# A change to a kernel

A Trainium2 kernel in raw Bass. Each change is traced through the code before it is run; then its result is given, and at the end why.

## The inputs

From the reference program:

~~~python
kernel_name = 'mk_seq_postln_d1_jaxref_r8_ae1b4d'
_drawn_inputs = setup_inputs
def setup_inputs(seed: int=0):
    np.random.seed(seed)
    _w = jnp.asarray
    def _L0_attn_setup():
        import jax, jax.numpy as jnp
        import numpy as np
        D_MODEL = 256
        H = 16
        D_K = D_MODEL // H
        key = jax.random.key(seed)
        ks = jax.random.split(key, 9)
        b, n, d = (2, 256, D_MODEL)
        s = 1.0 / np.sqrt(d)
        return {'x': jax.random.normal(ks[0], (b, n, d), jnp.float32), 'Wq': jax.random.normal(ks[1], (d, d), jnp.float32) * s, 'bq': jax.random.normal(ks[2], (d,), jnp.float32) * 0.01, 'Wk': jax.random.normal(ks[3], (d, d), jnp.float32) * s, 'bk': jax.random.normal(ks[4], (d,), jnp.float32) * 0.01, 'Wv': jax.random.normal(ks[5], (d, d), jnp.float32) * s, 'bv': jax.random.normal(ks[6], (d,), jnp.float32) * 0.01, 'Wo': jax.random.normal(ks[7], (d, d), jnp.float32) * s, 'bo': jax.random.normal(ks[8], (d,), jnp.float32) * 0.01}
    _L0_attn_in = _L0_attn_setup()
    def _L0_ffn_setup():
        import jax, jax.numpy as jnp
        import numpy as np
        B, S, H = (1, 128, 256)
        F = 128
        E = 16
        K = 2
        NS = 1
        ROUTE_SCALE = 1.0
        key = jax.random.key(seed)
        ks = jax.random.split(key, 8)
        def w(k, shape, fan_in):
            return jax.random.normal(k, shape, jnp.float32) * fan_in ** (-0.5)
        return {'hidden_states': jax.random.normal(ks[0], (B, S, H), jnp.float32), 'gate_w': w(ks[1], (H, E), H), 'expert_bias': jnp.zeros((E,), jnp.float32), 'shared_gate_w': w(ks[2], (H, F * NS), H), 'shared_up_w': w(ks[3], (H, F * NS), H), 'shared_down_w': w(ks[4], (F * NS, H), F * NS), 'experts_gate_up': w(ks[5], (E, H, 2 * F), H), 'experts_down': w(ks[6], (E, F, H), F)}
    _L0_ffn_in = _L0_ffn_setup()
    _d = {'L0_attn_x': _L0_attn_in['x'], 'L0_attn_Wq': _L0_attn_in['Wq'], 'L0_attn_bq': _L0_attn_in['bq'], 'L0_attn_Wk': _L0_attn_in['Wk'], 'L0_attn_bk': _L0_attn_in['bk'], 'L0_attn_Wv': _L0_attn_in['Wv'], 'L0_attn_bv': _L0_attn_in['bv'], 'L0_attn_Wo': _L0_attn_in['Wo'], 'L0_attn_bo': _L0_attn_in['bo'], 'L0_ffn_gate_w': _L0_ffn_in['gate_w'], 'L0_ffn_expert_bias': _L0_ffn_in['expert_bias'], 'L0_ffn_shared_gate_w': _L0_ffn_in['shared_gate_w'], 'L0_ffn_shared_up_w': _L0_ffn_in['shared_up_w'], 'L0_ffn_shared_down_w': _L0_ffn_in['shared_down_w'], 'L0_ffn_experts_gate_up': _L0_ffn_in['experts_gate_up'], 'L0_ffn_experts_down': _L0_ffn_in['experts_down']}
    _x0 = _d['L0_attn_x']
    _d['L0_attn_x'] = jax.random.normal(jax.random.fold_in(jax.random.key(seed), 1), (4, 1024, 256), dtype=_x0.dtype)
    del _x0
    return _d
def setup_inputs(seed=0):
    import zlib
    import numpy as np
    out = dict(_drawn_inputs(seed))
    spreads = {'L0_ffn_expert_bias': (0.0, 0.1)}
    factors = {'L0_attn_bq': 8.0, 'L0_attn_bk': 8.0}
    for name, (base, spread) in spreads.items():
        noise = np.random.default_rng([zlib.crc32(name.encode()), seed]).standard_normal(out[name].shape)
        drawn = base * np.exp(spread * noise) if base else spread * noise
        out[name] = jnp.asarray(drawn.astype(out[name].dtype))
    for name, factor in factors.items():
        out[name] = (out[name] * factor).astype(out[name].dtype)
    return out
~~~

## The kernel

This version passes the check below. Parts that the changes do not touch are left out, as marked.

~~~python
from contextlib import ExitStack
import numpy as np
import concourse.bass as bass
from concourse import mybir
F32 = mybir.dt.float32
BF16 = mybir.dt.bfloat16
I32 = mybir.dt.int32
U32 = mybir.dt.uint32
ALU = mybir.AluOpType
ACT = mybir.ActivationFunctionType
AX = mybir.AxisListType
CONSTANTS = 7
P = 128
B, N, D = 4, 1024, 256
H, DK = 16, 16
DC = D // P
GH = 4
# ... lines 18 to 20 left out
CH = 512
HALVES = N // CH
CT = CH // P
NT = N // P
TILES = B * NT
E, F, TOPK = 16, 128, 2
EPS = 1e-5
NEG = -1e30
PRODUCTS = [(0, 0), (0, 1), (1, 0), (0, 2), (2, 0), (1, 1)]
KS = len(PRODUCTS) * DK
KM = KS + 3
# ... lines 32 to 44 left out
RING = [4, 5, 7]
# ... lines 46 to 54 left out
    order, n, done, spent = [], 0, 0, 0
# ... lines 56 to 74 left out
RING_USERS = [item for item in ORDER if item[0] in ("max", "turn_max", "turn_out")]
# ... lines 76 to 82 left out
def ring_before(item, first, last, second=False):
    at = RING_USERS.index(item) - len(RING)
# ... lines 85 to 98 left out
def early_share(c, g):
    slot = (c - (2 * B - EARLY_CHUNKS)) * 6 + g
    if slot < 0:
# ... lines 102 to 121 stand in the diff
    eng.wait_ge(sem, value)
# ... lines 123 to 125 left out
def staggered(eng, stages, count, base=0, turns=None, until=None, beside=None):
    lag = max(b for b, _ in stages)
    def turn(t, k2, r):
        for behind, stage in stages:
            if isinstance(t, int) and not base <= t - behind < base + count:
                continue
            stage(t - behind, k2 + (r - behind) // 2, (r - behind) % 2)
    low, high = turns or (base, base + count + lag)
    start = max(base + lag + 2, low)
    start += start % 2
    end = min(base + count, high, until or high) // 2 * 2
    if start >= end:
# ... lines 138 to 143 stand in the diff
            turn(2 * j + 1, j, 1)
    for t in range(end, high):
        turn(t, t // 2, t % 2)
        if beside is not None:
            beside(t)
def build(nc, x, xT, Wq, bq, Wk, bk, Wv, bv, Wo, bo, gate_w, expert_bias, sg_w, su_w, sd_w, gu_w, down_w, out):
    with ExitStack() as ctx:
        def sb(name, shape, dt):
            return ctx.enter_context(nc.sbuf_tensor(name, shape, dt))
        def sem(name):
            return ctx.enter_context(nc.semaphore(name))
# ... lines 155 to 161 stand in the diff
        wv = sb("wv", [P, DC, D], F32)
        wo = sb("wo", [P, DC, D], F32)
# ... lines 164 to 174 left out
        ident_b = sb("ident_b", [P, P], BF16)
        mask_b = sb("mask_b", [P, P], BF16)
# ... lines 177 to 183 stand in the diff
        y_rows_all = v_home[:, :].rearrange("p (t d) -> p t d", d=ROW)
        y_all = y_rows_all[:, :, 0:D]
# ... lines 186 to 192 left out
        def piece(at, *dims):
            n = int(np.prod(dims))
            v = work[:, at:at + n]
            if len(dims) == 2:
                v = v.rearrange("p (a b) -> p a b", b=dims[1])
            if len(dims) == 3:
                v = v.rearrange("p (a b c) -> p a b c", b=dims[1], c=dims[2])
            return v
# ... lines 201 to 227 left out
        vg = [held.enter_context(nc.sbuf_tensor(f"vg{r}", [P, NT, GH, 32], F32)) for r in range(2)]
# ... lines 229 to 304 left out
        with ExitStack() as c1:
# ... lines 306 to 325 left out
                def store(c, b, half):
                    for t in range(4):
                        sp.wait_ge(lo_ready, c * 4 + t + 1)
                        sp.dma_start(
                            qk_parts[t // 2, :, bass.ds(b * D + (t % 2) * P, P), half * CH:(half + 1) * CH]
                            .rearrange("r p t -> p r t"), parts[t]).then_inc(stored[t], 16)
# ... lines 332 to 342 left out
            def _(pool):
# ... lines 344 to 357 left out
                pool.affine_select(out=wide_mask[:, CH - P:], in_=wide_mask[:, CH - P:], compare_op=ALU.is_ge, fill=NEG,
                                   base=0, pattern=[[-1, P]], channel_multiplier=1).then_inc(const_ready, 1)
                pool.affine_select(out=before_b[:, :], in_=before_b[:, :], compare_op=ALU.is_ge, fill=1.0, base=0,
                                   pattern=[[-1, P]], channel_multiplier=1).then_inc(const_ready, 1)
                for r in range(2):
# ... lines 363 to 369 stand in the diff
                        pool.wait_ge(mid_ready, c * 4 + t + 1)
                        pool.tensor_tensor(parts[t][:, 2, :], rest[t], parts[t][:, 1, :],
                                           ALU.subtract).then_inc(lo_ready, 1)
# ... lines 373 to 460 left out
                def project(c, b, half):
                    pe.wait_ge(xt_loaded[half], 16 * b + 16)
                    for t in range(4):
                        if isinstance(c, int) and c == 0 and t % 2 == 0:
                            pe.wait_ge(wqk_loaded[t // 2], 16)
                        wait_count(pe, rest_ready[t], c)
                        for h in range(DC):
                            mm = pe.matmul(ps[:, t, :], wqk[:, t // 2, h, (t % 2) * P:(t % 2 + 1) * P],
                                           xt[half][:, h, :], start=(h == 0), stop=(h == DC - 1))
                        mm.then_inc(proj_ready[t], 1)
                        if isinstance(c, int):
                            early(c, t)
                    for i in range(2):
                        if isinstance(c, int) and c == 0 and i == 0:
                            pe.wait_ge(wv_loaded, 16)
                        wait_count(pe, v_copied[i], c)
                        for j in range(2):
                            tt = 2 * i + j
                            for h in range(DC):
                                mm = pe.matmul(ps[:, 4 + i, j * D:(j + 1) * D],
                                               xt[half][:, h, tt * P:(tt + 1) * P], wv[:, h, :],
                                               start=(h == 0), stop=(h == DC - 1))
                        mm.then_inc(v_ready[i], 1)
                        if isinstance(c, int):
                            early(c, 4 + i)
                staggered(pe, [(0, project)], CHUNKS, until=CHUNKS - 4)
        with ExitStack() as c2:
# ... lines 488 to 490 left out
            SCORE_BANK, OUT_BANK = 0, 6
            blank_ready = sem("blank_ready")
            blank_stored = sem("blank_stored")
# ... lines 494 to 503 left out
            def _(sp):
                def step(i, r, more=True, load=True):
                    load_max(sp, i, r, 1)
                    if more:
                        if load:
                            wait_count(sp, pv_done, NU * i)
                            load_stacks(sp, i + 2, (r + 2) % STACKS)
                        load_max(sp, i + 1, (r + 1) % STACKS, 0)
                step(0, 0)
# ... lines 513 to 525 stand in the diff
                pool.memset(blank, 0.0).then_inc(blank_ready, 1)
                pool.wait_ge(blank_ready, 1)
                pool.iota(blank[:, :, D:ROW].bitcast(I32), [[P, TRASHES], [0, ROW - D]], base=TRASH,
                          channel_multiplier=1).then_inc(blank_ready, 1)
# ... lines 530 to 684 left out
        scores_all = sb("scores_all", [P, TILES, E], F32)
# ... lines 686 to 692 stand in the diff
            attnT = [piece(2048 + 1024 * r, DC, CH) for r in range(2)]
            xr = [piece(at, CT, D) for at in (0, 1024, 4096, 5120)]
# ... lines 695 to 699 left out
            enl = small("enl", [P, CT, E])
            biased = small("biased", [P, CT, E])
# ... lines 702 to 725 stand in the diff
            hx = [piece(2576 + 256 * r, 2, F) for r in range(2)]
            hxT = [piece(3088 + 256 * r, 2, P) for r in range(2)]
            home = small("home", [P, 2 * PAIRS], U32)
            zg = [piece(3600 + 512 * r, TOPK, D) for r in range(ZSLOTS)]
# ... lines 730 to 736 stand in the diff
            shift2 = [moments2[c][:, :, 0] for c in range(CHUNKS)]
# ... lines 738 to 753 left out
            route_step = sem("route_step")
            picked = sem("picked")
            counted = sem("counted")
            counts_used = sem("counts_used")
            chain = sem("chain")
            rows_ready = sem("rows_ready")
            blocks_ready = sem("blocks_ready")
# ... lines 761 to 781 left out
            gathered = [sem(f"gathered{r}") for r in range(ZSLOTS)]
# ... lines 783 to 785 left out
            moments2_ready = sem("moments2_ready")
# ... lines 787 to 807 stand in the diff
                for c in range(CHUNKS):
                    r = c % len(xr)
                    wait_count(sp, res_ready, c - len(xr) + 1)
                    sp.dma_start(xr[r], x_v[:, c * CT:(c + 1) * CT, :]).then_inc(x_loaded[r], 16)
                sp.dma_start(wgu[:, :, :, :].rearrange("p e c n -> p (e c) n"),
                             gu_w.rearrange("e (c p) n -> p (e c) n", p=P)).then_inc(wgu_loaded, 16)
# ... lines 814 to 848 stand in the diff
            def _(pool):
# ... lines 850 to 854 left out
                def deviation(c):
# ... lines 856 to 860 left out
                    pool.tensor_tensor(rstd[r][:, :], rstd[r][:, :], minus_half[:, :], ALU.pow).then_inc(rstd_step, 1)
                    pool.wait_ge(rstd_step, 3 * c + 3)
                    pool.tensor_tensor(shift[r], shift[r], rstd[r][:, :], ALU.mult).then_inc(rstd_ready, 1)
                def write_ids(j, low, high):
# ... lines 865 to 876 stand in the diff
                        in_=y_rows_all[:, t, :], in_offset=None).then_inc(scattered[g][j][q], 16)
                def send_home(n):
                    pool.wait_ge(home_ready, n + 1)
                    pool.wait_ge(z_copied, n + 1)
                    for k in range(2):
# ... lines 882 to 901 stand in the diff
                for c in range(CHUNKS):
                    deviation(c)
# ... lines 904 to 923 stand in the diff
                    act.wait_ge(aT_ready, c + 1)
                    wait_count(act, wo_ready, 2 * c - 2)
                    act.activation(attnT[c % 2], ps[:, 0:2, :], ACT.Copy).then_inc(aT_copied, 1)
                def norm(c):
                    r = c % 2
                    act.wait_ge(rstd_ready, c + 1)
                    for t in range(CT):
                        act.activation(y_all[:, c * CT + t, :], res[r][:, t, :], ACT.Identity,
                                       scale=rstd[r][:, t:t + 1], bias=shift[r][:, t:t + 1]).then_inc(y_saved, 1)
# ... lines 933 to 970 left out
                copy_y(CHUNKS - 1)
                gate(1, 0, 1)
# ... lines 973 to 987 stand in the diff
                    r = c % 2
                    wait_count(dve, y_saved, CT * (c - 1))
                    for i in range(2):
                        dve.wait_ge(xb_ready, CT * c + 2 * i + 2)
                        dve.wait_ge(wo_ready, 2 * c + i + 1)
                        ins = dve.tensor_tensor(res[r][:, 2 * i:2 * i + 2, :],
                                                ps[:, 2 + i, :].rearrange("p (t d) -> p t d", d=D),
                                                xr[c % len(xr)][:, 2 * i:2 * i + 2, :], ALU.add)
                    ins.then_inc(res_ready, 1)
                    dve.wait_ge(res_ready, c + 1)
                    for t in range(CT):
                        dve.bn_stats(stats[:, t, :], res[r][:, t, :]).then_inc(stats_ready, 1)
                    dve.wait_ge(stats_ready, CT * c + CT)
                    for t in range(CT):
                        dve.bn_aggr(moments[r][:, t, :], stats[:, t, :]).then_inc(moments_ready, 1)
                def route(c):
# ... lines 1004 to 1019 left out
                    dve.tensor_copy(chosen[:, :, tiles].rearrange("p j t -> p t j"), top_at[:, :, 0:TOPK])\
                        .then_inc(route_step, 1)
                links = [0]
                def link(ins):
                    links[0] += 1
# ... lines 1025 to 1060 stand in the diff
                    link(dve.tensor_copy(cnt[1], cnt[0]))
                    a, s = 1, 1
                    while s < E:
                        dve.tensor_copy(cnt[a + 1][:, 0:s], cnt[a][:, 0:s]).then_inc(chain, 1)
                        links[0] += 1
                        link(dve.tensor_tensor(cnt[a + 1][:, s:E], cnt[a][:, s:E], cnt[a][:, 0:E - s], ALU.add))
# ... lines 1067 to 1091 stand in the diff
                    dve.tensor_tensor(gact[c % 2], gact[c % 2], ps[:, 4 * (c % 2) + 1, :], ALU.mult)\
                        .then_inc(hid_ready, 1)
                def shared_add(c):
                    for i in range(2):
                        dve.wait_ge(down_ready, 2 * c + i + 1)
                        dve.wait_ge(y_saved, CT * (c + 1))
                        tiles = slice(c * CT + 2 * i, c * CT + 2 * i + 2)
# ... lines 1099 to 1114 left out
                def combine(u):
                    c, t = u // CT, u % CT
                    z, a = zg[u % ZSLOTS], acc[c]
                    dve.wait_ge(gathered[u % ZSLOTS], 16 * (u // ZSLOTS + 1))
                    dve.scalar_tensor_tensor(a[:, t, :], z[:, 0, :], weight[:, 0, u:u + 1], sh_all[:, u, :],
                                             ALU.mult, ALU.add).then_inc(first_added, 1)
                    dve.wait_ge(first_added, u + 1)
                    dve.scalar_tensor_tensor(a[:, t, :], z[:, 1, :], weight[:, 1, u:u + 1], a[:, t, :],
                                             ALU.mult, ALU.add).then_inc(both_added, 1)
                    dve.wait_ge(both_added, u + 1)
# ... lines 1125 to 1153 stand in the diff
                shared_hidden(1)
# ... lines 1155 to 1161 left out
                shared_hidden(3)
# ... lines 1163 to 1172 stand in the diff
                shared_hidden(7)
                shared_add(6)
                block_experts(1, ends)
# ... lines 1176 to 1185 stand in the diff
                    b, half = divmod(c, HALVES)
                    wait_count(pe, aT_copied, c)
                    for h in range(DC):
                        groups = slice(b * GROUPS + h * GROUPS // DC, b * GROUPS + (h + 1) * GROUPS // DC)
                        for t in range(CT):
                            mm = pe.transpose(ps[:, h, t * P:(t + 1) * P],
# ... lines 1192 to 1194 left out
                def project(c):
                    pe.wait_ge(aT_copied, c + 1)
                    wait_count(pe, res_ready, c)
                    for i in range(2):
                        for t in (2 * i, 2 * i + 1):
                            for h in range(DC):
                                mm = pe.matmul(ps[:, 2 + i, (t % 2) * D:(t % 2 + 1) * D],
                                               attnT[c % 2][:, h, t * P:(t + 1) * P], wo[:, h, :],
                                               start=(h == 0), stop=(h == DC - 1))
                        mm.then_inc(wo_ready, 1)
# ... lines 1205 to 1212 left out
                def logits(c):
                    pe.wait_ge(yT_copied, c + 1)
                    wait_count(pe, enl_ready, c)
                    for t in range(CT):
                        for h in range(DC):
                            mm = pe.matmul(ps[:, 6, t * E:(t + 1) * E],
                                           yT_all[:, h, (c * CT + t) * P:(c * CT + t + 1) * P], gate[:, h, :],
                                           start=(h == 0), stop=(h == DC - 1))
# ... lines 1221 to 1230 stand in the diff
                                             (wsu, 4 * r + 1, up_ready, hid_ready)):
                        wait_count(pe, used, c - 1)
                        for h in range(DC):
                            mm = pe.matmul(ps[:, bank, :], w[:, h, :], yT_all[:, h, bass.ds(c * CH, CH)],
# ... lines 1235 to 1266 left out
                def turn_hidden(n, k2, r):
                    pe.wait_ge(hx_ready, n + 1)
                    wait_count(pe, hxT_copied, n - 1)
                    for k in range(2):
                        mm = pe.transpose(ps[:, 4 + r, k * P:(k + 1) * P], hx[r][:, k, :], ident[:, :])
                    mm.then_inc(hxT_ready, 1)
                def down(n, k2, r):
                    pe.wait_ge(hxT_copied, n + 1)
                    wait_count(pe, z_copied, n - 1)
                    for k in range(2):
                        e = picks["down"][k]
                        mm = pe.matmul(ps[:, 6 + r, D * k:D * (k + 1)], hxT[r][:, k, :],
                                       wdn[:, bass.ds(e, 1), :].squeeze(1), start=True, stop=True)
                    mm.then_inc(z_ready, 1)
# ... lines 1281 to 1290 stand in the diff
                        logits(t - 2)
# ... lines 1292 to 1317 left out
def kernel(**inputs):
# ... lines 1319 to 1332 left out
    for name in _INS:
        a = _np.ascontiguousarray(given[name])
        arrays[f"in_{name}"] = a
        args.append(nc.dram_tensor(f"in_{name}", a.shape, _mybir.dt.from_np(a.dtype), kind="ExternalInput").ap())
    args.append(nc.dram_tensor("out_0", (B, N, D), _mybir.dt.float32, kind="ExternalOutput").ap())
# ... lines 1338 to 1340 left out
~~~

## The check

Each version is built for the chip and then run in the instruction-level simulator with its race detector on. The run must end, and the outputs must be finite and agree with the reference within bounds. A version can fail by a data race, a semaphore race, a deadlock, NaN or inf, wrong values, a read of memory that it has not written, or a refusal by the build. The simulator fills memory that was never written with NaN and refuses most reads of bytes that still belong to an earlier tile.

## Change 1, to the kernel above

~~~diff
--- before.py
+++ after.py
@@ -102,20 +102,32 @@
         return []
     per = len(EARLY) / (6 * EARLY_CHUNKS)
     return list(range(round(slot * per), round((slot + 1) * per)))
-SECTIONS = 2
 CHUNKS = B * HALVES
-SEC_CHUNKS = CHUNKS // SECTIONS
-SEC_TILES = TILES // SECTIONS
-SEC_BLOCKS = SEC_TILES * TOPK + E
-SEC_PAIRS = SEC_BLOCKS // 2
-SEC_ROWS = SEC_BLOCKS * P
-PAIRS = SECTIONS * SEC_PAIRS
+SPLIT = (5, 3)
+SECTIONS = len(SPLIT)
+SEC_TILES = [CT * c for c in SPLIT]
+SEC_BLOCKS = [t * TOPK + E for t in SEC_TILES]
+SEC_PAIRS = [n // 2 for n in SEC_BLOCKS]
+CHUNK_AT, TILE_AT, BLOCK_AT, PAIR_AT = [[sum(of[:g]) for g in range(SECTIONS + 1)]
+                                        for of in (SPLIT, SEC_TILES, SEC_BLOCKS, SEC_PAIRS)]
+MOST_TILES, MOST_BLOCKS = max(SEC_TILES), max(SEC_BLOCKS)
+PAIRS = PAIR_AT[SECTIONS]
 ROW = D + 4
 TRASH = TOPK * TILES * P
 TRASHES = 12
-FILLS = SEC_BLOCKS // TRASHES
 ZSLOTS = 8
 ZS = 6
+def fills():
+    parts = []
+    for g in range(SECTIONS):
+        n = 0
+        while n < SEC_BLOCKS[g]:
+            at = (BLOCK_AT[g] + n) % TRASHES
+            size = min(TRASHES - at, SEC_BLOCKS[g] - n)
+            parts.append((g, n, at, size))
+            n += size
+    return parts
+FILLS = fills()
 def wait_count(eng, sem, value):
     if isinstance(value, int) and value <= 0:
         return
@@ -138,6 +150,8 @@
         start = end = high
     for t in range(low, start):
         turn(t, t // 2, t % 2)
+        if beside is not None:
+            beside(t)
     if start < end:
         with eng.Fori(start // 2, end // 2) as j:
             turn(2 * j, j, 0)
@@ -155,7 +169,7 @@
         def dram(name, shape, dt):
             return nc.dram_tensor(name, shape, dt, kind="Internal").ap()
         qk_parts = dram("qk_parts", (2, 3, B * D, N), BF16)
-        y_sorted = [dram(f"y_sorted{g}", (SEC_ROWS, ROW), F32) for g in range(SECTIONS)]
+        y_sorted = [dram(f"y_sorted{g}", (SEC_BLOCKS[g] * P, ROW), F32) for g in range(SECTIONS)]
         z_back = dram("z_back", (TRASH + TRASHES * P, D), F32)
         ps = ctx.enter_context(nc.psum_tensor("ps", [P, 8, CH], F32))
         wqk = sb("wqk", [P, 2, DC, D], F32)
@@ -177,7 +191,7 @@
         before_b = sb("before_b", [P, P], BF16)
         ones_b = sb("ones_b", [P, P], BF16)
         iota_e = sb("iota_e", [P, E], F32)
-        iota_blk = sb("iota_blk", [P, SEC_BLOCKS], F32)
+        iota_blk = sb("iota_blk", [P, MOST_BLOCKS], F32)
         minus_half = sb("minus_half", [P, CT], F32)
         v_home = sb("v_home", [P, TILES * ROW], F32)
         v_all = v_home[:, 0:STEPS * NT * GW].rearrange("p (a b c) -> p a b c", b=NT, c=GW)
@@ -363,7 +377,7 @@
                     pool.memset(vg[r][:, :, :, DK:32], 1.0).then_inc(ones_ready, 1)
                 pool.iota(iota_e[:, :], [[1, E]], base=0, channel_multiplier=0,
                           allow_small_or_imprecise_dtypes=True).then_inc(const_ready, 1)
-                pool.iota(iota_blk[:, :], [[1, SEC_BLOCKS]], base=0, channel_multiplier=0,
+                pool.iota(iota_blk[:, :], [[1, MOST_BLOCKS]], base=0, channel_multiplier=0,
                           allow_small_or_imprecise_dtypes=True).then_inc(const_ready, 1)
                 def low(c, b, half):
                     for t in range(4):
@@ -513,13 +527,13 @@
                 sp.wait_ge(blank_ready, 2)
                 for i in range(1, 14):
                     step(i, i % STACKS)
-                    g, fill = divmod(i - 1, FILLS)
-                    if g < SECTIONS:
-                        sp.dma_start(y_sorted[g][fill * P * TRASHES:(fill + 1) * P * TRASHES, :]
-                                     .rearrange("(b p) d -> p b d", p=P), blank).then_inc(blank_stored, 16)
+                    if i <= len(FILLS):
+                        g, n, at, size = FILLS[i - 1]
+                        sp.dma_start(y_sorted[g][n * P:(n + size) * P, :]
+                                     .rearrange("(b p) d -> p b d", p=P), blank[:, at:at + size, :]).then_inc(blank_stored, 16)
                 step(14, 14 % STACKS, load=False)
                 step(15, 15 % STACKS, more=False)
-                sp.wait_ge(blank_stored, 16 * SECTIONS * FILLS)
+                sp.wait_ge(blank_stored, 16 * len(FILLS))
             @blk.gpsimd
             def _(pool):
                 pool.memset(vg[2][:, :, :, DK:32], 1.0).then_inc(ones_ready, 1)
@@ -686,7 +700,7 @@
         chosen = sb("chosen", [P, TOPK, TILES], F32)
         weight = sb("weight", [P, TOPK, TILES], F32)
         row_of = sb("row_of", [P, TOPK, TILES], U32)
-        block_expert = sb("block_expert", [P, SECTIONS * SEC_BLOCKS], U32)
+        block_expert = sb("block_expert", [P, BLOCK_AT[SECTIONS]], U32)
         with ExitStack() as c3:
             def small(name, shape, dt=F32):
                 return c3.enter_context(nc.sbuf_tensor(name, shape, dt))
@@ -702,24 +716,24 @@
             top = small("top", [P, CT, 8])
             top_at = small("top_at", [P, CT, 8], U32)
             gact = [wqk[:, r, :, :].rearrange("p c n -> p (c n)") for r in range(2)]
-            TE = SEC_TILES * E
-            def by_tile(words):
-                return words.rearrange("p (t e) -> p t e", e=E)
-            picks_at = wv[:, :, :].rearrange("p c n -> p (c n)")
-            pick = [by_tile(picks_at[:, TE * j:TE * (j + 1)]) for j in range(TOPK)]
+            TE = MOST_TILES * E
+            def by_tile(words, at, g):
+                return words[:, at:at + SEC_TILES[g] * E].rearrange("p (t e) -> p t e", e=E)
+            picks = small("picks", [P, TOPK * TE])
+            pick = [[by_tile(picks, TE * j, g) for j in range(TOPK)] for g in range(SECTIONS)]
             at = 2 * TE
-            sorting = small("sorting", [P, at + SEC_BLOCKS + (2 * TOPK + 1) * SEC_TILES])
-            run = [by_tile(sorting[:, TE * j:TE * (j + 1)]) for j in range(2)]
-            over = piece(4096, SEC_BLOCKS, E)
-            before_blk = sorting[:, at:at + SEC_BLOCKS]
-            at += SEC_BLOCKS
-            row_f, top_s = [sorting[:, at + k * TOPK * SEC_TILES:at + (k + 1) * TOPK * SEC_TILES]
-                            .rearrange("p (j t) -> p j t", j=TOPK) for k in range(2)]
-            at += 2 * TOPK * SEC_TILES
-            sum_s = sorting[:, at:at + SEC_TILES]
+            sorting = small("sorting", [P, at + MOST_BLOCKS + (2 * TOPK + 1) * MOST_TILES])
+            run = [[by_tile(sorting, TE * j, g) for j in range(2)] for g in range(SECTIONS)]
+            over_at = 4096
+            before_at = at
+            at += MOST_BLOCKS
+            row_f, top_s = [[sorting[:, at + k * TOPK * MOST_TILES:at + k * TOPK * MOST_TILES + TOPK * SEC_TILES[g]]
+                             .rearrange("p (j t) -> p j t", j=TOPK) for g in range(SECTIONS)] for k in range(2)]
+            at += 2 * TOPK * MOST_TILES
+            sum_s = [sorting[:, at:at + SEC_TILES[g]] for g in range(SECTIONS)]
             cnt = [bv_all[:, E * j:E * (j + 1)] for j in range(8)]
             cnt_i = [bv_all[:, E * (8 + j):E * (9 + j)].bitcast(I32) for j in range(2)]
-            pick_b = small("pick_b", [P, SEC_TILES, E], BF16)
+            pick_b = small("pick_b", [P, MOST_TILES + 1, E], BF16)
             ys = [piece(2 * ROW * r, 2, ROW) for r in range(2)]
             ysT = [piece(1040 + 512 * r, DC, 2, P) for r in range(2)]
             gx = [piece(2064 + 256 * r, 2, F) for r in range(2)]
@@ -730,7 +744,8 @@
             acc_all = stacks[:, :, :, :, :].rearrange("p a b c d -> p (a b c d)").bitcast(F32) \
                 .rearrange("p (t d) -> p t d", d=D)
             acc = [acc_all[:, c * CT:(c + 1) * CT, :] for c in range(CHUNKS)]
-            zs = [acc_all[:, SEC_TILES + 2 * r:SEC_TILES + 2 * r + 2, :] for r in range(ZS)]
+            zs = [y_all[:, 2 * r:2 * r + 2, :] for r in range(ZS)]
+            assert 2 * ZS <= SEC_TILES[0]
             moments2 = [small(f"second_moments{r}", [P, CT, 2]) for r in range(CHUNKS)]
             stats2 = small("second_stats", [P, CT, 6])
             rstd2 = [small(f"second_rstd{r}", [P, CT]) for r in range(CHUNKS)]
@@ -787,21 +802,16 @@
             rstd2_step = sem("rstd2_step")
             rstd2_ready = sem("rstd2_ready")
             normed = sem("normed")
-            shift_step = sem("shift_step")
-            out_ready = sem("out_ready")
             out_stored = [sem(f"out_stored{c}") for c in range(CHUNKS)]
             x_v = x.rearrange("b (t p) d -> p (b t) d", p=P)
             o_v = out.rearrange("b (t p) d -> p (b t) d", p=P)
             RS = 4 + 2 * CT
             y_rows = [y_sorted[g].rearrange("(n p) d -> p n d", p=P) for g in range(SECTIONS)]
             z_tiles = z_back[0:TRASH, :].rearrange("(j t p) d -> p t j d", j=TOPK, p=P)
-            LAST_FROM = SEC_PAIRS + 9
-            SENT_BEFORE = 12
+            LAST_FROM = PAIR_AT[1] + 6
+            SENT_BEFORE = 16
             COUNT_BANK = 7
-            NORM_BEHIND = 2 * CT + 2
-            def last_tiles(t, tiles=SEC_TILES):
-                low, high = [4 * (s - LAST_FROM) // 3 for s in (t, t + 1)]
-                return [u for u in range(low, high) if 0 <= u < tiles]
+            NORM_BEHIND = 8
             blk = c3.enter_context(nc.Block())
             @blk.sync
             def _(sp):
@@ -814,35 +824,30 @@
                 def load_z(u):
                     wait_count(sp, both_added, u - ZSLOTS + 1)
                     sp.dma_start(zg[u % ZSLOTS], z_tiles[:, u]).then_inc(gathered[u % ZSLOTS], 16)
-                def store(c):
-                    sp.wait_ge(out_ready, c + 1)
-                    sp.dma_start(o_v[:, c * CT:(c + 1) * CT, :], acc[c]).then_inc(out_stored[c], 16)
                 def z_complete(g):
                     for r in range(ZS):
-                        sp.wait_ge(z_stored[r], 32 * (g + 1) * SEC_PAIRS // ZS)
+                        sp.wait_ge(z_stored[r], 32 * len(range(r, PAIR_AT[g + 1], ZS)))
                 def beside_rows(n):
                     if n == LAST_FROM:
                         z_complete(0)
-                    for u in last_tiles(n):
-                        load_z(u)
+                    if LAST_FROM <= n < LAST_FROM + TILE_AT[1]:
+                        load_z(n - LAST_FROM)
                 for g in range(SECTIONS):
                     def load_rows(n, k2, r):
                         wait_count(sp, ysT_ready, n - 1)
                         wait_count(sp, home_ready, n - 1)
-                        sp.dma_start(ys[r], y_rows[g][:, bass.ds(2 * n - g * SEC_BLOCKS, 2), :])\
+                        sp.dma_start(ys[r], y_rows[g][:, bass.ds(2 * n - BLOCK_AT[g], 2), :])\
                             .then_inc(ys_loaded[r], 16)
                     for j in range(TOPK):
                         for q in range(2):
-                            sp.wait_ge(scattered[g][j][q], 16 * SEC_TILES // 2)
-                    staggered(sp, [(0, load_rows)], SEC_PAIRS, base=g * SEC_PAIRS,
+                            sp.wait_ge(scattered[g][j][q], 16 * SEC_TILES[g] // 2)
+                    staggered(sp, [(0, load_rows)], SEC_PAIRS[g], base=PAIR_AT[g],
                               until=LAST_FROM if g else None, beside=beside_rows if g else None)
-                store(0)
-                store(1)
+                for u in range(PAIRS - LAST_FROM, TILE_AT[1]):
+                    load_z(u)
                 z_complete(1)
-                for u in range(SEC_TILES, TILES):
+                for u in range(TILE_AT[1], TILES):
                     load_z(u)
-                    if u in (SEC_TILES + ZSLOTS, SEC_TILES + ZSLOTS + 2):
-                        store(2 + (u - SEC_TILES - ZSLOTS) // 2)
                 for c in range(CHUNKS):
                     sp.wait_ge(out_stored[c], 16)
             @blk.gpsimd
@@ -865,12 +870,12 @@
                     pool.iota(y_ids[:, low:high, :], [[P, high - low], [0, ROW - D]], base=(j * TILES + low) * P,
                               channel_multiplier=1).then_inc(ids_written, 1)
                 def scatter(g, i):
-                    j, t = divmod(i, SEC_TILES)
-                    q, first = divmod(t, SEC_TILES // 2)
-                    t += g * SEC_TILES
+                    j, t = divmod(i, SEC_TILES[g])
+                    q, first = divmod(t, SEC_TILES[g] // 2)
+                    t += TILE_AT[g]
                     if j == 1 and first == 0:
-                        pool.wait_ge(scattered[g][0][q], 16 * SEC_TILES // 2)
-                        write_ids(1, t, t + SEC_TILES // 2)
+                        pool.wait_ge(scattered[g][0][q], 16 * SEC_TILES[g] // 2)
+                        write_ids(1, t, t + SEC_TILES[g] // 2)
                         pool.wait_ge(ids_written, 2 * g + q + 2)
                     pool.indirect_dma_start(
                         out=y_sorted[g], out_offset=bass.IndirectOffsetOnAxis(ap=row_of[:, j, t:t + 1], axis=0),
@@ -882,20 +887,16 @@
                         pool.indirect_dma_start(
                             out=z_back, out_offset=bass.IndirectOffsetOnAxis(ap=home[:, 2 * n + k:2 * n + k + 1], axis=0),
                             in_=zs[n % ZS][:, k, :], in_offset=None).then_inc(z_stored[n % ZS], 16)
-                def second_deviation(c, shifted=False):
-                    r = c
+                def second_deviation(c):
                     pool.wait_ge(moments2_ready, CT * c + CT)
-                    pool.tensor_scalar(rstd2[r][:, :], moments2[r][:, :, 1], EPS, None, ALU.add)\
+                    pool.tensor_scalar(rstd2[c][:, :], moments2[c][:, :, 1], EPS, None, ALU.add)\
                         .then_inc(rstd2_step, 1)
-                    pool.wait_ge(rstd2_step, c + 1)
-                    last = pool.tensor_tensor(rstd2[r][:, :], rstd2[r][:, :], minus_half[:, :], ALU.pow)
-                    if shifted:
-                        last.then_inc(shift_step, 1)
-                        pool.tensor_scalar(shift2[r], moments2[r][:, :, 0], -1.0, None, ALU.mult)\
-                            .then_inc(shift_step, 1)
-                        pool.wait_ge(shift_step, 2 * (c + 1 - SEC_CHUNKS))
-                        last = pool.tensor_tensor(shift2[r], shift2[r], rstd2[r][:, :], ALU.mult)
-                    last.then_inc(rstd2_ready, 1)
+                    pool.tensor_scalar(shift2[c], moments2[c][:, :, 0], -1.0, None, ALU.mult).then_inc(rstd2_step, 1)
+                    pool.wait_ge(rstd2_step, 3 * c + 2)
+                    pool.tensor_tensor(rstd2[c][:, :], rstd2[c][:, :], minus_half[:, :], ALU.pow)\
+                        .then_inc(rstd2_step, 1)
+                    pool.wait_ge(rstd2_step, 3 * c + 3)
+                    pool.tensor_tensor(shift2[c], shift2[c], rstd2[c][:, :], ALU.mult).then_inc(rstd2_ready, 1)
                 write_ids(0, 0, TILES)
                 add_bias(0)
                 add_bias(1)
@@ -904,20 +905,21 @@
                     if c + 2 < CHUNKS:
                         add_bias(c + 2)
                 pool.wait_ge(ids_written, 1)
-                SCATTERS = TOPK * SEC_TILES
+                SCATTERS = [TOPK * t for t in SEC_TILES]
                 for g in range(SECTIONS):
                     pool.wait_ge(rows_ready, g + 1)
-                    for i in range(SCATTERS if g == 0 else SENT_BEFORE):
+                    for i in range(SCATTERS[0] if g == 0 else SENT_BEFORE):
                         scatter(g, i)
+                deviations = 0
                 for n in range(PAIRS):
                     send_home(n)
-                    for i in range(SENT_BEFORE + 2 * n, min(SENT_BEFORE + 2 * n + 2, SCATTERS)):
+                    for i in range(SENT_BEFORE + 2 * n, min(SENT_BEFORE + 2 * n + 2, SCATTERS[1])):
                         scatter(1, i)
-                    c, left = divmod(n - (LAST_FROM + 1), 3)
-                    if 0 <= c < SEC_CHUNKS and left == 0:
-                        second_deviation(c)
-                for c in range(SEC_CHUNKS, CHUNKS):
-                    second_deviation(c, shifted=True)
+                    if n == LAST_FROM + CT * deviations + 1 and CT * deviations < TILE_AT[1]:
+                        second_deviation(deviations)
+                        deviations += 1
+                for c in range(deviations, CHUNKS):
+                    second_deviation(c)
             @blk.scalar
             def _(act):
                 def copy_attn(c):
@@ -973,15 +975,25 @@
                 exp(CHUNKS - 1)
                 staggered(act, [(0, gate)], CHUNKS, turns=(2, CHUNKS))
                 act.wait_ge(wgu_loaded, 16)
-                staggered(act, [(0, turned), (1, silu), (3, result)], PAIRS, until=2)
-                for c in range(SEC_CHUNKS, CHUNKS):
-                    act.wait_ge(rstd2_ready, c + 1)
-                    for t in range(CT):
-                        act.activation(acc[c][:, t, :], acc[c][:, t, :], ACT.Identity,
-                                       scale=rstd2[c][:, t:t + 1], bias=shift2[c][:, t:t + 1])\
-                            .then_inc(normed, 1)
-                    act.wait_ge(normed, CT * (c + 1 - SEC_CHUNKS))
+                def second_norm(u):
+                    c, t = u // CT, u % CT
+                    if t == 0:
+                        act.wait_ge(rstd2_ready, c + 1)
+                    act.activation(acc[c][:, t, :], acc[c][:, t, :], ACT.Identity,
+                                   scale=rstd2[c][:, t:t + 1], bias=shift2[c][:, t:t + 1]).then_inc(normed, 1)
+                def store(c):
+                    act.wait_ge(normed, CT * (c + 1))
                     act.dma_start(o_v[:, c * CT:(c + 1) * CT, :], acc[c]).then_inc(out_stored[c], 16)
+                def last_stage(t):
+                    u = t - LAST_FROM - NORM_BEHIND
+                    if u > 0 and u % CT == 0:
+                        store(u // CT - 1)
+                    if u >= 0:
+                        second_norm(u)
+                staggered(act, [(0, turned), (1, silu), (3, result)], PAIRS, until=2, beside=last_stage)
+                for t in range(PAIRS + 3, LAST_FROM + NORM_BEHIND + TILES):
+                    last_stage(t)
+                store(CHUNKS - 1)
             @blk.vector
             def _(dve):
                 def residual(c):
@@ -1025,36 +1037,29 @@
                     ins.then_inc(chain, 1)
                     dve.wait_ge(chain, links[0])
                 def tiles_of(g):
-                    return slice(g * SEC_TILES, (g + 1) * SEC_TILES)
+                    return slice(TILE_AT[g], TILE_AT[g + 1])
                 def pick_experts(g):
-                    dve.wait_ge(route_step, RS * SEC_CHUNKS * (g + 1))
+                    dve.wait_ge(route_step, RS * CHUNK_AT[g + 1])
+                    T = SEC_TILES[g]
                     for j in range(TOPK):
-                        link(dve.tensor_tensor(pick[j], iota_e[:, :].unsqueeze(1).broadcast_to((P, SEC_TILES, E)),
-                                               chosen[:, j, tiles_of(g)].unsqueeze(2).broadcast_to((P, SEC_TILES, E)),
+                        link(dve.tensor_tensor(pick[g][j], iota_e[:, :].unsqueeze(1).broadcast_to((P, T, E)),
+                                               chosen[:, j, tiles_of(g)].unsqueeze(2).broadcast_to((P, T, E)),
                                                ALU.is_equal))
-                    dve.tensor_tensor(pick_b[:, :, :], pick[0], pick[1], ALU.add).then_inc(picked, 1)
+                    link(dve.memset(pick_b[:, T:T + 1, :], 0.0))
+                    dve.tensor_tensor(pick_b[:, 0:T, :], pick[g][0], pick[g][1], ALU.add).then_inc(picked, 1)
                 def weights(g):
-                    prod = run[0]
+                    prod, top_g, sum_g = run[g][0], top_s[g], sum_s[g]
                     for j in range(TOPK):
-                        link(dve.tensor_tensor(prod, pick[j], scores_all[:, tiles_of(g), :], ALU.mult))
-                        link(dve.tensor_reduce(top_s[:, j, :], prod, AX.X, ALU.add))
-                    link(dve.tensor_tensor(sum_s, top_s[:, 0, :], top_s[:, 1, :], ALU.add))
-                    link(dve.tensor_scalar(sum_s, sum_s, 1e-20, None, ALU.add))
-                    link(dve.reciprocal(sum_s, sum_s))
-                    link(dve.tensor_tensor(weight[:, :, tiles_of(g)], top_s,
-                                           sum_s.unsqueeze(1).broadcast_to((P, TOPK, SEC_TILES)), ALU.mult))
+                        link(dve.tensor_tensor(prod, pick[g][j], scores_all[:, tiles_of(g), :], ALU.mult))
+                        link(dve.tensor_reduce(top_g[:, j, :], prod, AX.X, ALU.add))
+                    link(dve.tensor_tensor(sum_g, top_g[:, 0, :], top_g[:, 1, :], ALU.add))
+                    link(dve.tensor_scalar(sum_g, sum_g, 1e-20, None, ALU.add))
+                    link(dve.reciprocal(sum_g, sum_g))
+                    link(dve.tensor_tensor(weight[:, :, tiles_of(g)], top_g,
+                                           sum_g.unsqueeze(1).broadcast_to((P, TOPK, SEC_TILES[g])), ALU.mult))
                 def expert_ends(g):
                     dve.wait_ge(counted, g + 1)
-                    link(dve.tensor_copy(run[0], ps[:, COUNT_BANK, SEC_TILES * E:].rearrange("p (t e) -> p t e", e=E)))
-                    at, s = 0, 1
-                    while s < SEC_TILES:
-                        dve.tensor_copy(run[1 - at][:, 0:s, :], run[at][:, 0:s, :]).then_inc(chain, 1)
-                        links[0] += 1
-                        link(dve.tensor_tensor(run[1 - at][:, s:SEC_TILES, :], run[at][:, s:SEC_TILES, :],
-                                               run[at][:, 0:SEC_TILES - s, :], ALU.add))
-                        at, s = 1 - at, 2 * s
-                    assert at == 0
-                    total = run[at][:, SEC_TILES - 1, :]
+                    total = ps[:, COUNT_BANK, SEC_TILES[g] * E:(SEC_TILES[g] + 1) * E]
                     link(dve.tensor_scalar(cnt_i[0], total, float(P - 1), None, ALU.add))
                     link(dve.tensor_scalar(cnt_i[1], cnt_i[0], P.bit_length() - 1, None, ALU.arith_shift_right))
                     link(dve.tensor_copy(cnt[0], cnt_i[1]))
@@ -1067,25 +1072,25 @@
                         a, s = a + 1, 2 * s
                     link(dve.tensor_tensor(cnt[a + 1], cnt[a], cnt[0], ALU.subtract))
                     link(dve.tensor_scalar(cnt[a + 1], cnt[a + 1], float(P), None, ALU.mult))
-                    return run[at], cnt[a], cnt[a + 1]
-                def rows(g, up_to, first):
-                    count = ps[:, COUNT_BANK, :].rearrange("p (j t e) -> p j t e", j=2, e=E)
-                    base, prod = up_to, run[1]
-                    link(dve.tensor_tensor(base, base, count[:, 1], ALU.subtract))
-                    dve.tensor_tensor(base, base, count[:, 0], ALU.add).then_inc(counts_used, 1)
+                    return cnt[a], cnt[a + 1]
+                def rows(g, first):
+                    base, prod = run[g]
+                    inside = ps[:, COUNT_BANK, 0:SEC_TILES[g] * E].rearrange("p (t e) -> p t e", e=E)
+                    dve.tensor_tensor(base, inside, first.unsqueeze(1).broadcast_to((P, SEC_TILES[g], E)), ALU.add)\
+                        .then_inc(counts_used, 1)
                     dve.wait_ge(counts_used, g + 1)
-                    link(dve.tensor_tensor(base, base, first.unsqueeze(1).broadcast_to((P, SEC_TILES, E)), ALU.add))
                     for j in range(TOPK):
-                        link(dve.tensor_tensor(prod, pick[j], base, ALU.mult))
-                        link(dve.tensor_reduce(row_f[:, j, :], prod, AX.X, ALU.add))
-                    dve.tensor_copy(row_of[:, :, tiles_of(g)], row_f).then_inc(rows_ready, 1)
+                        link(dve.tensor_tensor(prod, pick[g][j], base, ALU.mult))
+                        link(dve.tensor_reduce(row_f[g][:, j, :], prod, AX.X, ALU.add))
+                    dve.tensor_copy(row_of[:, :, tiles_of(g)], row_f[g]).then_inc(rows_ready, 1)
                 def block_experts(g, ends):
-                    link(dve.tensor_tensor(over, iota_blk[:, :].unsqueeze(2).broadcast_to((P, SEC_BLOCKS, E)),
-                                           ends.unsqueeze(1).broadcast_to((P, SEC_BLOCKS, E)), ALU.is_ge))
+                    n = SEC_BLOCKS[g]
+                    over, before_blk = piece(over_at, n, E), sorting[:, before_at:before_at + n]
+                    link(dve.tensor_tensor(over, iota_blk[:, 0:n].unsqueeze(2).broadcast_to((P, n, E)),
+                                           ends.unsqueeze(1).broadcast_to((P, n, E)), ALU.is_ge))
                     link(dve.tensor_reduce(before_blk, over, AX.X, ALU.add))
                     link(dve.tensor_scalar(before_blk, before_blk, float(E - 1), None, ALU.min))
-                    dve.tensor_copy(block_expert[:, g * SEC_BLOCKS:(g + 1) * SEC_BLOCKS], before_blk)\
-                        .then_inc(blocks_ready, 1)
+                    dve.tensor_copy(block_expert[:, BLOCK_AT[g]:BLOCK_AT[g + 1]], before_blk).then_inc(blocks_ready, 1)
                 def shared_hidden(c):
                     dve.wait_ge(gact_ready, c + 1)
                     dve.wait_ge(up_ready, c + 1)
@@ -1125,29 +1130,18 @@
                     dve.bn_stats(stats2[:, t, :], a[:, t, :]).then_inc(stats2_ready, 1)
                     dve.wait_ge(stats2_ready, u + 1)
                     dve.bn_aggr(moments2[c][:, t, :], stats2[:, t, :]).then_inc(moments2_ready, 1)
-                def second_norm(u):
-                    c, t = u // CT, u % CT
-                    if t == 0:
-                        dve.wait_ge(rstd2_ready, c + 1)
-                    a = acc[c][:, t, :]
-                    ins = dve.tensor_scalar(a, a, moments2[c][:, t, 0:1],
-                                            rstd2[c][:, t:t + 1], ALU.subtract, ALU.mult)
-                    if t == CT - 1:
-                        ins.then_inc(out_ready, 1)
                 def last_stage(t):
-                    for u in last_tiles(t, SEC_TILES + NORM_BEHIND):
-                        if u < SEC_TILES:
-                            combine(u)
-                        if u >= NORM_BEHIND:
-                            second_norm(u - NORM_BEHIND)
-                for t in range(CHUNKS):
-                    residual(t)
-                    if t == SEC_CHUNKS + 2:
-                        up_to, ends, first_row = expert_ends(0)
-                        rows(0, up_to, first_row)
-                    if t >= 2:
+                    if LAST_FROM <= t < LAST_FROM + TILES:
+                        combine(t - LAST_FROM)
+                for t in range(CHUNKS + 1):
+                    if t < CHUNKS:
+                        residual(t)
+                    if t == CHUNK_AT[1] + 2:
+                        ends, first_row = expert_ends(0)
+                        rows(0, first_row)
+                    if 2 <= t < CHUNKS:
                         route(t - 2)
-                    if t == SEC_CHUNKS + 1:
+                    if t == CHUNK_AT[1] + 1:
                         pick_experts(0)
                 shared_hidden(0)
                 route(CHUNKS - 2)
@@ -1163,10 +1157,10 @@
                 shared_add(2)
                 shared_hidden(4)
                 shared_add(3)
-                up_to, ends, first_row = expert_ends(1)
+                ends, first_row = expert_ends(1)
                 shared_hidden(5)
                 shared_add(4)
-                rows(1, up_to, first_row)
+                rows(1, first_row)
                 shared_hidden(6)
                 shared_add(5)
                 weights(1)
@@ -1176,10 +1170,8 @@
                 shared_add(7)
                 staggered(dve, [(0, take_home), (1, hidden), (2, hidden_turned)], PAIRS, until=LAST_FROM // 2 * 2,
                           beside=last_stage)
-                for t in range(PAIRS + 2, LAST_FROM + 3 * (SEC_TILES + NORM_BEHIND) // 4 + 1):
+                for t in range(PAIRS + 2, LAST_FROM + TILES):
                     last_stage(t)
-                for u in range(SEC_TILES, TILES):
-                    combine(u)
             @blk.tensor
             def _(pe):
                 def turn_attn(c):
@@ -1221,10 +1213,13 @@
                     mm.then_inc(logit_ready, 1)
                 def count_picks(g):
                     pe.wait_ge(picked, g + 1)
-                    pb = pick_b[:, :, :].rearrange("p t e -> p (t e)")
-                    pe.matmul(ps[:, COUNT_BANK, 0:SEC_TILES * E], before_b[:, :], pb, start=True, stop=True)
-                    pe.matmul(ps[:, COUNT_BANK, SEC_TILES * E:], ones_b[:, :], pb, start=True, stop=True)\
-                        .then_inc(counted, 1)
+                    ends = (SEC_TILES[g] + 1) * E
+                    pb = pick_b[:, 0:SEC_TILES[g] + 1, :].rearrange("p t e -> p (t e)")
+                    pe.matmul(ps[:, COUNT_BANK, 0:ends], before_b[:, :], pb, start=True, stop=False)
+                    for t in range(1, SEC_TILES[g] + 1):
+                        mm = pe.matmul(ps[:, COUNT_BANK, t * E:ends], ones_b[:, :], pb[:, 0:ends - t * E],
+                                       start=False, stop=(t == SEC_TILES[g]))
+                    mm.then_inc(counted, 1)
                 def shared_gate_up(c, b, r):
                     pe.wait_ge(yT_copied, c + 1)
                     for w, bank, s, used in ((wsg, 4 * r, gate_ready, gact_ready),
@@ -1281,10 +1276,13 @@
                 def shared_turns(low, high):
                     staggered(pe, [(0, shared_gate_up), (1, shared_down)], CHUNKS, turns=(low, high))
                 turn_attn(0)
-                for t in range(CHUNKS):
-                    project(t)
-                    if t == SEC_CHUNKS + 2:
+                for t in range(CHUNKS + 1):
+                    if t < CHUNKS:
+                        project(t)
+                    if t == CHUNK_AT[1] + 2:
                         count_picks(0)
+                    if t == CHUNKS:
+                        break
                     if t + 1 < CHUNKS:
                         turn_attn(t + 1)
                     if t >= 2:
~~~

### Trace

1. Hunks in order.
- Constants: `SPLIT = (5, 3)` gives SEC_TILES [20,12], SEC_BLOCKS [56,40], SEC_PAIRS [28,20], BLOCK_AT [0,56,96], PAIR_AT [0,28,48]. `FILLS` becomes a list.
- `staggered` also calls `beside` in its first loop.
- `y_sorted`, `iota_blk` and the blank fills are resized.
- `picks` leaves `wv`. `sorting`, `over`, `pick_b` are resized, and `zs` moves from `acc_all` to `y_all` tiles 0..11.
- Sync: `z_complete`, `beside_rows`, stores removed.
- Pool: scatter halves, `second_deviation` and its schedule.
- Scalar: second norm and all stores.
- Vector: picks, counts, rows, last stage. Tensor: `count_picks` becomes a chain of matmuls in bank 7.

2. Fills. For g=0, n=0,12,24,36 take size 12 and n=48 takes at=0, size 8. For g=1, (56+0)%12=8 gives size 4, then 12,12,12 reaches 40. That is 9 parts, and the loop `range(1, 14)` issues all 9. The wait is 144 = 16*9. Does a trash row get two unordered writers? Block b has trash index b%12 globally, and pair n covers blocks 2n,2n+1, so reuse comes six pairs later, on the same `n % ZS` slot. The mapping matches the old one.

3. `count_picks(0)`: ends = 21*16 = 336 columns, inside the 512 of bank 7. The first matmul has start=True over 0:336 and sets every bit there. For t=1..20 the output is t*16:336 and the moving operand is 336-16t columns wide, so widths agree. Tile j receives before·pick[j] plus ones·pick[j-t] for t=1..j. Column block 20 receives before·0 plus all 20 totals. For g=1, ends = 208. The PSUM page says a non-first matmul adds where the bit is set, and stop changes nothing on the chip, so there the unstopped leading columns are readable.

4. Who writes pick_b block T? `link(dve.memset(pick_b[:, T:T + 1, :], 0.0))` waits on chain before the `picked` instruction. On g=1, block 12 is rewritten. Has tensor finished reading? `expert_ends(0)` waited for counted>=1 earlier on vector. Closed.

5. Schedule of section 0 counting. Vector picks at t=6, after route(4), and waits RS*5, which is route 0..4. Tensor counts at t=7 after project(7). route(4) needs logits(4), issued by tensor at t=6. Vector at t=7 runs residual(7), whose wo_ready precedes the count, then `expert_ends(0)`. Turn t=8 does nothing: tensor breaks and vector meets no condition. No cycle in the printed order. The scalar loop is left out; the dependency is the old one shifted a turn.

6. Rows. `inside` already holds rank plus earlier tiles, equal to the old inclusive prefix minus own plus before. Adding `first` gives the row. One PSUM input, one SBUF input: legal. `total` reads PSUM on vector, also legal, and its link completes before rows. `counts_used` sits on the last bank 7 read. Could count_picks(1) overwrite the bank too soon? It needs picked>=2, which vector issues after rows(0) waited counts_used>=1.

7. Sizes: `picks` 640 words, `run` 2*320, then 56, then row_f and top_s 40 each, sum_s 20, total 796 as allocated. For g=1 the views are shorter slices. `over` spans work words 4096..4992, inside the old xr[2] range up to 5120, still ahead of any zg load. Growth is 2560+624+160+32 = 3376 bytes; most SBUF allocations are left out, so no total can be formed. `picks["down"]` in tensor code needs another binding, which the printed lines do not show; `pick` views are built right after `picks`.

8. zs in y tiles 0..11: who still reads those bytes? The section 0 scatters read them, but sync waits `scattered[0][j][q]` >= 16*10 for all four before load_rows(0), and result(0) follows from that load. shared_add precedes `hidden` on vector, and result needs hidden through hx_ready, hxT_copied, z_ready. Section 1 scatters read tiles 20..31 only. Could sh_all be y_all? Then the section 1 scatter could already send rows altered by shared_add(5) to shared_add(7), so the passing design excludes it. Columns D:ROW are not touched by zs.

9. Scatters. g=0: q=0 at i=20, q=1 at i=30 wait for 160, with ids_written 2 and 3. g=1: i=12 and i=18 wait for 96, with 4 and 5. SENT_BEFORE 16 plus pairs n=0..3 sends i=16..23, 24 in all. Pairs 0..3 need only section 0 rows, so sync waiting for section 1 holds nothing up.

10. `z_complete(0)`: r=0..3 wait 160 (5 pairs), r=4,5 wait 128 (4 pairs). Could pair 28, slot 4, supply part of the 128? Slot reuse requires pair 22 stored before the slot is rewritten; the wait itself is in left-out `result`, unchanged. Final: 8 pairs each, 256.

11. Loops. Sync g=1: t=28,29 plain (beside idle), loop 30..33, then 34..47 with load_z(0..13), afterwards 14..19, z_complete(1), 20..31. Vector: beside at 0..3 idle, loop 4..33, 34..49 combine 0..15, then 50..65 combine 16..31. Scalar: until=2 makes start=end=high=51, so beside runs once for 0..50, then 51..73, covering u=0..31. Stores 0..6 occur at u=4..28, then store(7).

12. Deadlock question. Pool deviation(0) after n=35 waits for combine(3), vector t=37, which needs silu(36) at scalar t=37; scalar reaches that since result(33), the last one ahead of it, needs pair 27 stored only. Scalar second_norm(0) at t=42 needs deviation(0), which needs result(35) at t=38. Deviation(1), n=39, needs combine(7), vector t=41, while norm(4) is at scalar t=46. Deviation(2), n=43: combine(11) at t=45, norm(8) at 50. Deviation(3), n=47: send_home(47) needs result(47) at scalar t=50, norm(12) is at 54. The remaining 4..7 follow. Tile 20 needs z_complete(1), already possible because send_home(47) precedes deviation(3).

13. `second_deviation`: two increments, wait 3c+2, pow, wait 3c+3, product raises rstd2_ready. shift2 = -mean*rstd, and Identity computes rstd*a+shift2. acc is rewritten only after moments2_ready covers all four bn reads. Normed waits 4(c+1) before each store; sync ends on out_stored. The removed shift_step and out_ready have no printed user left.

14. Weighing. No failing line was found. The riskiest new access is the write of zs over y tiles 0..11, closed by `sp.wait_ge(scattered[g][j][q], 16 * SEC_TILES[g] // 2)` and the vector order ahead of `hidden`. Residual risk is SBUF space (3376 bytes more) and unseen uses of renamed constants. The forecast is that the version passes.

Verdict before the run: it passes the check (chance of passing: 77 in 100).

### Result

The version passed the check. It also gave the right result on a Trainium2 chip.

## Why change 1 passed

A near version failed with a data race:

~~~text
RaceCondition: Single-core race (core 0)
WRITE(z_back) without proper synchronization with prior op WRITE(z_back) that updates z_stored5 to 16, but this WRITE only waited on z_stored5 >= 0. Both are SDMA packets (numbered per (queue, engine) ring, over the whole run, in the order their producers registered them): prior is packet #74 on SWDGE queue 0 (qPoolDynamic) engine 4; current is packet #82 on SWDGE queue 0 (qPoolDynamic) engine 4: same ring (engine 4), but no packet from #74 up to (not including) #82 carries DMB or WB, and a bit on the later packet itself orders nothing before it. Remedy: DMB or WB on the earlier packet (or one [cut]
[cut]
~~~

From that version to this one:

~~~diff
--- before.py
+++ after.py
@@ -115,8 +115,18 @@
 ROW = D + 4
 TRASH = TOPK * TILES * P
-TRASHES = 8
-FILLS = [(g, n) for g in range(SECTIONS) for n in range(0, SEC_BLOCKS[g], TRASHES)]
+TRASHES = 12
 ZSLOTS = 8
-ZS = 8
+ZS = 6
+def fills():
+    parts = []
+    for g in range(SECTIONS):
+        n = 0
+        while n < SEC_BLOCKS[g]:
+            at = (BLOCK_AT[g] + n) % TRASHES
+            size = min(TRASHES - at, SEC_BLOCKS[g] - n)
+            parts.append((g, n, at, size))
+            n += size
+    return parts
+FILLS = fills()
 def wait_count(eng, sem, value):
     if isinstance(value, int) and value <= 0:
@@ -519,7 +529,7 @@
                     step(i, i % STACKS)
                     if i <= len(FILLS):
-                        g, n = FILLS[i - 1]
-                        sp.dma_start(y_sorted[g][n * P:(n + TRASHES) * P, :]
-                                     .rearrange("(b p) d -> p b d", p=P), blank).then_inc(blank_stored, 16)
+                        g, n, at, size = FILLS[i - 1]
+                        sp.dma_start(y_sorted[g][n * P:(n + size) * P, :]
+                                     .rearrange("(b p) d -> p b d", p=P), blank[:, at:at + size, :]).then_inc(blank_stored, 16)
                 step(14, 14 % STACKS, load=False)
                 step(15, 15 % STACKS, more=False)
~~~

Each sorted block starts filled with trash row ids. Rows that hold no token are sent to those rows of `z_back` by `send_home`, and nothing stands between two such writes except the slot wait on `z_stored[n % ZS]`. That wait is in left-out lines; the message's "only waited on z_stored5 >= 0" and the pass both point to it.

The rule, from the code, is that pairs sharing trash rows must be at least `ZS` pairs apart, so that the slot waits stand between them. `at = (BLOCK_AT[g] + n) % TRASHES` gives global block b the trash index b % 12. Pair n holds blocks 2n and 2n+1, so its rows return six pairs later, and `ZS = 6` puts that pair on the same semaphore. The uneven split could have broken this: section 1 starts at block 56, and 56 % 12 = 8. The short first part (index 8, size 4) keeps the phase.

The near version had `TRASHES = 8` and `ZS = 8`. Trash rows returned after four pairs, the slot after eight. Pair 5 (blocks 10, 11) uses indices 2 and 3, and so does pair 9 (blocks 18, 19) on slot 1. The message names `z_stored5` at 16, the first write of pair 5; the later write is likely pair 9's, which the message does not name. The DMA page agrees that DMAs on one engine and queue are unordered without a completion wait.

The trace in hindsight. The forecast was right. Step 2 decided it: it recounted the nine fill parts and found that trash rows recur "six pairs later, on the same `n % ZS` slot", exactly the relation the near version lacks. Step 10's slot reuse, and the same relation in step 2, rest on a wait in left-out `result` lines. Step 5 leaves out the scalar loop. Step 8's answer about `sh_all` is inferred from the passing design. Step 7 could form no SBUF total and left `picks["down"]` open. The result settles the space and name doubts, since the version built and ran, and the chip run gave the right result as well.

To carry over. When section sizes, the number of dump rows or the number of staging slots change in a scatter like this one, check that two writes to the same dump row are always at least as many pairs apart as there are staging slots, across the section boundary too.
